# A change to a kernel

A Trainium2 kernel in raw Bass. Each change is traced through the code before it is run; then its result is given, and at the end why.

## The inputs

The reference program's inputs, by name, type and shape:

~~~text
L0_attn_x: float32 [4, 1024, 256]
L0_attn_mask: bool [512, 512]
L0_attn_Wq: float32 [256, 256]
L0_attn_Wk: float32 [256, 256]
L0_attn_Wv: float32 [256, 256]
L0_attn_Wout: float32 [256, 256]
L0_ffn_gate_w: float32 [10, 256]
L0_ffn_gate_b: float32 [10]
L0_ffn_expert_w: float32 [8, 256, 256]
L0_ffn_expert_b: float32 [8, 256]
L1_attn_Wq: float32 [256, 256]
L1_attn_Wk: float32 [16, 256]
L1_attn_Wv: float32 [16, 256]
L1_ffn_w_freq_real: float32 [256, 256]
L1_ffn_w_freq_imag: float32 [256, 256]
L1_ffn_bias: float32 [256]
~~~

## The kernel

This version passes the check below. Parts that the changes do not touch are left out, as marked.

~~~python
from contextlib import ExitStack
import numpy as np
import concourse.bass as bass
from concourse import mybir
F32 = mybir.dt.float32
BF16 = mybir.dt.bfloat16
U32 = mybir.dt.uint32
F32R = mybir.dt.float32r
ALU = mybir.AluOpType
ACT = mybir.ActivationFunctionType
AX = mybir.AxisListType
P = 128
B, S, D, H = 4, 1024, 256, 16
DH = D // H
KC = D // P
TILES = B * S // P
CHUNK = 4
CHUNKS = TILES // CHUNK
CT = CHUNK * P
HG = 4
GROUPS = B * H // HG
GF = HG * DH
HALVES = 2 * GROUPS
HQ = S // 2
KT = S // P
QT = HQ // P
PARTS = 2
Q_PARTS = (0, 0, 1)
K_PARTS = (0, 1, 0)
ROWS = len(Q_PARTS) * DH
ROW_TILE = 64
HPS = HG // 2
VW = 32
BLOCK = 32
EXPERTS, NULLS = 8, 2
GATES = EXPERTS + NULLS
# ... lines 37 to 39 left out
def ge(engine, semaphore, value):
    if isinstance(value, int) and value <= 0:
        return
    engine.wait_ge(semaphore, value)
# ... lines 44 to 49 left out
    def __init__(self, engine, semaphore):
        self.engine, self.semaphore, self.base, self.count = engine, semaphore, 0, 0
# ... lines 52 to 55 left out
def chunk_loop(engine, body, first, last=CHUNKS - 1, chain=None, per_chunk=0):
    lead, loops = 1, (CHUNKS - 4) // 2
    for c in range(first, lead):
        body(0, c)
    before = chain.count if chain else 0
    with engine.Fori(0, loops) as J:
        if chain:
            chain.base, chain.count = J * (2 * per_chunk), before
        body(J, lead)
        body(J, lead + 1)
        assert not chain or chain.count == before + 2 * per_chunk, (chain.count, before)
    if chain:
        chain.base = (loops - 1) * 2 * per_chunk
    for c in range(lead + 2 * loops, last + 1):
        body(0, c)
def on(J, u, by=0):
    return not isinstance(J, int) or 0 <= u + by < CHUNKS
class Memory:
    def __init__(self, nc, ctx):
        def sb(name, shape, dt=F32):
            return ctx.enter_context(nc.sbuf_tensor(name, shape, dt))
        self.x = sb("x_res", [P, TILES, D])
        self.z = sb("z_res", [P, GROUPS, KT, GF])
        self.v = sb("v_res", [P, GROUPS, KT, GF])
        self.mean = sb("mean_first", [P, TILES])
        self.rstd = sb("rstd_first", [P, TILES])
        self.q_stack = sb("q_stack", [P, 4, HPS, HQ], F32R)
        self.k_stack = sb("k_stack", [P, 2, HPS, S], F32R)
        self.v_group = sb("v_group", [P, 2, KT, HG, VW])
        self.scratch = sb("scratch", [P, SCRATCH])
        self.ident = sb("ident", [P, P])
        self.wout = sb("wout", [P, KC, D])
        self.wq1 = sb("wq1", [P, KC, D])
        self.wk1 = sb("wk1", [P, KC, DH])
        self.wv1 = sb("wv1", [P, KC, DH])
        self.gate_w = sb("gate_w_sb", [P, KC, GATES])
        self.gate_b = sb("gate_b_sb", [P, GATES])
        self.expert_w = sb("expert_w_sb", [P, KC, EXPERTS, D])
        self.expert_b = sb("expert_b_sb", [EXPERTS, D])
        self.index = sb("index_row", [P, EXPERTS])
        self.fold = sb("fold", [P, KC, D])
        self.eps = sb("eps_col", [P, CHUNK])
        self.minus_half = sb("minus_half", [P, CHUNK])
        self.minus_one = sb("minus_one", [P, CHUNK])
        self.per_word = sb("per_word", [P, CHUNK])
        self.zeros = sb("zeros", [P, BLOCK])
        self.minus_max = sb("minus_max", [P, 2, BLOCK])
        self.psum = ctx.enter_context(nc.psum_tensor("psum", [P, 8, 512], F32))
class Loads:
    def __init__(self, nc, ctx):
        def sem(name):
            return ctx.enter_context(nc.semaphore(name))
        self.x_first = [sem("x_loaded0"), sem("x_loaded1")]
        self.x_rest = sem("x_loaded_rest")
        self.projection, self.dft, self.rest = sem("proj_w_loaded"), sem("dft_loaded"), sem("rest_loaded")
        self.ones_set, self.ones_stored = sem("ones_set"), sem("ones_stored")
        self.n_projection = self.n_rest = 0
        self.n_dft = 16 * 5
# ... lines 114 to 117 left out
def setup(nc, m, io, loads, ones_dram):
    with ExitStack() as ctx:
        block = ctx.enter_context(nc.Block())
        @block.sync
        def _(sp):
            for c in range(2):
                load_x(sp, m, io, c, loads.x_first[c])
            sp.wait_ge(loads.ones_set, 1)
            sp.dma_start(ones_dram, m.k_stack[ROWS:ROWS + PARTS, :, :, :].bitcast(F32).rearrange(
                "s g h t -> s (g h t)")).then_inc(loads.ones_stored, 16)
        @block.scalar
        def _(act):
            act.dma_start(m.ident[:, :], io["ident"]).then_inc(loads.projection, 16)
            for dst, name in ((m.wq0, "wq0"), (m.wk0, "wk0"), (m.wv0, "wv0")):
                act.dma_start(dst[:, :, :], chunked(io[name])).then_inc(loads.projection, 16)
            loads.n_projection = 16 * 4
        @block.vector
        def _(dve):
# ... lines 136 to 141 left out
            dve.memset(m.k_stack[32:64, :, :, :].bitcast(F32), 1.0).then_inc(loads.ones_set, 1)
        @block.gpsimd
        def _(pool):
            pool.memset(m.k_stack[96:128, :, :, :].bitcast(F32), 1.0)
def load_x(sp, m, io, c, semaphore):
    x_view = io["x"].rearrange("(t p) d -> p t d", p=P)
    sp.dma_start(m.x[:, c * CHUNK:(c + 1) * CHUNK, :], x_view[:, c * CHUNK:(c + 1) * CHUNK, :]).then_inc(semaphore, 16)
def load_later_weights(sp, m, io, loads):
    rest = [(m.gate_b[:, :], io["gate_b"]),
            (m.index[:, :], io["index"]), (m.expert_b[:, :], io["expert_b"])]
    for dst, name in ((m.wout, "wout"), (m.wq1, "wq1"), (m.wk1, "wk1"), (m.wv1, "wv1"), (m.gate_w, "gate_w")):
        rest.append((dst[:, :, :], chunked(io[name])))
    experts = io["expert_w"].rearrange("e (c p) n -> p c e n", p=P)
    rest += [(m.expert_w[:, c, :, :], experts[:, c, :, :]) for c in range(KC)]
    for dst, src in rest:
        sp.dma_start(dst, src).then_inc(loads.rest, 16)
        loads.n_rest += 16
def load_filter(sp, m, io, loads):
    for dst, name in zip(dft_views(m), ("dft_cos", "dft_sin", "dft_minus_cos", "w_real", "w_imag")):
        sp.dma_start(dst, chunked(io[name])).then_inc(loads.dft, 16)
class Stacks:
    EARLY_HALVES = 2
    def __init__(self, nc, ctx, m, layer, q_dram, k_dram):
        self.m, self.shared, self.q_dram, self.k_dram = m, layer == 1, q_dram, k_dram
        self.q_loaded = [ctx.enter_context(nc.semaphore(f"q_loaded{i}_{layer}")) for i in range(4)]
        self.k_loaded = [ctx.enter_context(nc.semaphore(f"k_loaded{i}_{layer}")) for i in range(2)]
        self.ones_loaded = ctx.enter_context(nc.semaphore(f"ones_loaded_{layer}"))
        self.stored = [ctx.enter_context(nc.semaphore(f"{name}_stored_{layer}")) for name in "qk"]
# ... lines 170 to 172 left out
    def load_q(self, sp, J, r):
        slot, qh = r % 4, r % 2
        src = self.of_group(self.q_dram, 2 * J + r // 2)[:, :, :, :, qh * HQ:(qh + 1) * HQ]
        for side in range(2):
            for j, part in enumerate(Q_PARTS):
                at = side * ROW_TILE + j * DH
                sp.dma_start(self.m.q_stack[at:at + DH, slot, :, :].bitcast(F32),
                             src[:, part, side, :, :]).then_inc(self.q_loaded[slot], 16)
    def load_k(self, sp, J, r):
        slot = r % 2
        if self.shared:
            b = (2 * J + r) // (GROUPS // B)
            src = self.k_dram[bass.ds(b, 1), :, :, :].rearrange("o s (h d) t -> d (o s) h t", h=1)
        else:
            src = self.of_group(self.k_dram, 2 * J + r)
        for side in range(2):
            for j, part in enumerate(K_PARTS):
                if self.shared:
                    one = src[:, part, :, :].to_broadcast([DH, HPS, S])
                else:
# ... lines 193 to 209 stand in the diff
    xt_full, xt_ready = sem("xt_full"), sem("xt_ready")
    v_full, v_copied = sem("v_full"), sem("v_copied")
    full = [sem("q_full"), sem("k_full")]
    high = [sem("q_high"), sem("k_high")]
    low = [sem("q_low"), sem("k_low")]
    stored = stacks.stored
# ... lines 216 to 218 left out
    W = CHUNK * D
# ... lines 220 to 222 left out
    parts = [cut((2 + i * PARTS) * W, W * PARTS).bitcast(F32R).rearrange(
# ... lines 224 to 226 left out
    var = ctx.enter_context(nc.sbuf_tensor(f"var_{layer}", [P, CHUNK], F32))
    rstd = ctx.enter_context(nc.sbuf_tensor(f"rstd_{layer}", [P, 2, CHUNK], F32))
    dve_chain, pool_chain = Chain(nc.vector, dve_steps), Chain(nc.gpsimd, pool_steps)
    EARLY = 2 if shared else 0
# ... lines 231 to 236 left out
    def sync(sp):
        def body(J, u):
            if not on(J, u):
                return
            c, _, b, qh = at(J, u)
            for i, dram in enumerate((stacks.q_dram, stacks.k_dram)):
                sp.wait_ge(low[i], c + 1)
                dst = dram[bass.ds(b, 1), :, :, qh * CT:(qh + 1) * CT]
                if i == 1 and shared:
                    sp.dma_start(dst.rearrange("o s r t -> r (o s) t"),
                                 parts[i][0:KR, :, 0, :].bitcast(F32)).then_inc(stored[i], 16)
# ... lines 248 to 253 stand in the diff
                stacks.load_q(sp, 0, 0)
                stacks.load_k(sp, 0, 0)
            if isinstance(c, int) and c == CHUNKS - 2:
                stacks.load_q(sp, 0, 1)
        if loads:
            for c in range(2, CHUNKS):
                load_x(sp, m, io, c, loads.x_rest)
            load_later_weights(sp, m, io, loads)
        if shared:
            for side in range(2):
# ... lines 264 to 270 stand in the diff
    def gpsimd(pool, part="rest"):
        def body(J, u):
            if not on(J, u, 2):
                return
            c, nxt = 2 * J + u, u % 2
            pool.wait_ge(stats_ready, c + 3)
            pool_chain.then(pool.tensor_tensor(var[:, :], mv[:, nxt, :, 1], m.eps[:, :], ALU.add))
            pool.tensor_tensor(rstd[:, nxt, :], var[:, :], m.minus_half[:, :], ALU.pow).then_inc(rstd_ready, 1)
# ... lines 279 to 291 stand in the diff
                dve.wait_ge(rstd_ready, c + 2)
                ge(dve, xt_ready, c)
                for t in range(CHUNK):
                    ins = dve.tensor_scalar(xln[nxt][:, t, :], m.x[:, bass.ds((c + 1) * CHUNK + t, 1), :],
                                            mv[:, nxt, t, 0:1], rstd[:, nxt, t:t + 1], ALU.subtract, ALU.mult)
                ins.then_inc(xln_ready, 1)
# ... lines 298 to 303 stand in the diff
                    dve.wait_ge(sem, n)
                if loads and not isinstance(J, int):
                    dve.wait_ge(loads.x_rest, 16 * (CHUNKS - 2))
                for t in range(CHUNK):
                    ins = dve.bn_stats(bn[:, t, :], m.x[:, bass.ds((c + 2) * CHUNK + t, 1), :])
                dve_chain.then(ins, bare=True)
# ... lines 310 to 326 stand in the diff
            ge(act, stored[i], 16 * c)
            r = slice(0, rows[i])
            act.copy(parts[i][r, 0, 0:blocks[i], :], in_psum(i)).then_inc(high[i], 1)
        def body(J, u):
            c, par, b, qh = at(J, u)
            if on(J, u):
                take_high(0, c)
                take_high(1, c)
            if on(J, u, 1):
                act.wait_ge(xt_full, c + 2)
                ge(act, v_full, c)
                act.copy(xt[(u + 1) % 2], m.psum[:, XT_BANK:XT_BANK + 2, :]).then_inc(xt_ready, 1)
# ... lines 339 to 355 stand in the diff
            if on(J, u):
                pe.wait_ge(xt_ready, c + 1)
# ... lines 358 to 388 stand in the diff
            def _(pool):
                gpsimd(pool)
            @block.tensor
            def _(pe):
                tensor(pe)
            @block.scalar
            def _(act):
                scalar(act)
            @block.vector
            def _(dve):
                vector(dve)
            @block.sync
# ... lines 401 to 432 stand in the diff
        FOLD_BANK = S_BANK + 2
        def fold_step(pe, k):
            which, j, i, kc = k // 8, k // 4 % 2, k // 2 % 2, k % 2
            pairs = (((w_real, cos), (w_imag, sin)), ((w_real, sin), (w_imag, minus_cos)), ((a_t, cos), (nb_t, sin)))
            left, right = pairs[which][i]
            if k == 0:
                pe.wait_ge(loads.dft, loads.n_dft)
                pe.wait_ge(item_done, starts[HALVES - 1])
            if k == 8:
                pe.wait_ge(scaled, 1)
            if k == 16:
                pe.wait_ge(item_done, starts[HALVES - 1])
# ... lines 445 to 450 left out
        for where, count in zip(DRAIN, (1, 2, 1, 2, 2, 0, 1, 1, 1, 1, 2, 2) if loads else (0, 1, 1, 1, 1, 1, 1, 1, 1, 0, 0, 0)):
            FOLDS[where] = range(at + (0 if loads else 16), at + count + (0 if loads else 16))
            at += count
        def fold_copy(act, i):
            dst, scale = ((a_t, 1.0 / D), (nb_t, 1.0 / D), (m.fold[:, :, :], 1.0))[i]
# ... lines 456 to 462 left out
        def items(n):
            out = []
            for s in range(KT):
                second = s < KT // 2
                half = n + 1 if second else n + 2
                if 0 <= half < HALVES:
                    out += [(s, "unit", SIDE * side + QT * second + s % QT) for side in range(2)]
                if s == 2 and 0 <= n - 1 < HALVES:
# ... lines 471 to 476 stand in the diff
        starts, k = {}, 0
        for n in range(FIRST, LAST + 1):
            starts[n] = k
            k += len(items(n))
        FULL = len(items(LOOP_FROM))
        def start_of(J, r, per=PER):
# ... lines 483 to 489 stand in the diff
                if chain:
                    chain.base, chain.count = J * (per * per_period), before
                for r in range(LOOP_FROM, LOOP_FROM + per):
                    period(J, r)
                assert not chain or chain.count == before + per * per_period
            if chain:
                chain.base = (loops - 1) * per * per_period
            for n in range(LOOP_FROM + per * loops, LAST + 1):
                period(0, n)
# ... lines 499 to 502 left out
        def out_at(r):
            return [i for i, it in enumerate(items(r)) if it[1] == "out"][0]
        block = ctx.enter_context(nc.Block())
        @block.sync
        def _(sp):
            def period(J, r):
# ... lines 509 to 518 stand in the diff
                if not static or stacks.EARLY_HALVES <= n + 3 < HALVES:
                    stacks.load_q(sp, J, r + 3)
                if r % 2 == 0 and (not static or (n >= 2 and n // 2 + 1 < GROUPS)):
# ... lines 522 to 538 stand in the diff
        @block.gpsimd
        def _(pool):
            def v_copy(J, g):
                if shared:
                    b = (2 * J + g) // (GROUPS // B)
                    src = m.v[:, bass.ds(b * (GROUPS // B), 1), :, 0:DH].rearrange("p o t (h d) -> p (o t) h d", h=1)
                    src = src.to_broadcast([P, KT, HG, DH])
                else:
                    src = m.v[:, bass.ds(2 * J + g, 1), :, :].rearrange("p o t (h d) -> p (o t) h d", h=HG)
                pool.tensor_copy(m.v_group[:, g % 2, :, :, 0:DH], src).then_inc(v_ready, 1)
            def period(J, r):
                n = PER * J + r
                static = isinstance(J, int)
                if r % 2 == 0 and (not static or (n >= 2 and n // 2 + 1 < GROUPS)):
                    pool.wait_ge(pv_done, n * KT)
                    v_copy(J, r // 2 + 1)
# ... lines 555 to 566 stand in the diff
                loop(pool, period)
# ... lines 568 to 574 stand in the diff
                c, stage = FRONT_AT[n]
                if stage == 0:
                    done = GROUPS // B * 2 * (c // 2) + 2 * (GROUPS // B) - 1 + c % 2
                    pool.wait_ge(item_done, starts[done] + out_at(done) + 1)
                nxt["gpsimd"](pool, "front", c, stage)
            nxt["gpsimd"](pool, "early")
        @block.tensor
        def _(pe):
            def unit_half(J, unit, index, slot, half_r, kh):
                side, pair, t = unit // SIDE, unit // QT % HPS, unit % QT
                if kh == 0:
                    ge(pe, item_done, index - 1)
                if unit == 0 and kh == 0:
                    pe.wait_ge(q_loaded[half_r % 4], 96 * (J + half_r // 4 + 1))
                    pe.wait_ge(k_loaded[half_r // 2 % 2], 96 * (J + half_r // 4 + 1))
# ... lines 590 to 594 left out
                if kh == 1:
                    ins.then_inc(item_full, 1)
            def out_item(J, r, index, slot, half_r):
# ... lines 598 to 602 left out
                ins.then_inc(item_full, 1)
            def pv(J, r, s):
                n = PER * J + r
                pe.wait_ge(exp_done, n * (KT * HG) + HG * (s + 1))
# ... lines 607 to 614 left out
            def st(J, r, s, at):
                n = PER * J + r
                i, h = s * HG + at, HEAD_AT[at]
                if shared and r == 0 and i == 0:
                    pe.wait_ge(stacks.ones_loaded, 32)
                if i == 0:
                    pe.wait_ge(max_loaded[r % 2], MAX_LOADS * (2 * J + r // 2 + 1))
                bank, depth = st_ring(r, i)
                last = i - depth if i >= depth or depth > ST_BANKS else {0: -2, 1: -1, 2: -3}[i]
                if r == HALVES - 2 and i == KT * HG // 2:
                    pe.wait_ge(item_done, starts[HALVES - 1])
                ge(pe, exp_done, n * (KT * HG) + last + 1)
                rows = slice(h % 2 * ROW_TILE, h % 2 * ROW_TILE + ROWS + PARTS)
                pe.matmul(m.psum[:, bank, :],
                          m.k_stack[rows, r // 2 % 2, h // 2, s * P:(s + 1) * P],
                          m.q_stack[rows, r % 4, h // 2, :], start=True, stop=True).then_inc(st_full, 1)
            def fill(J, r, s, units, half_r):
                for _, _, unit, index, slot in units:
                    for kh in range(2):
                        unit_half(J, unit, index, slot, half_r, kh)
# ... lines 635 to 638 left out
            def period(J, r):
                on = 0 <= r < HALVES
                todo = ring(J, r)
                for s in range(KT):
# ... lines 643 to 647 left out
                    for side in range(2 if on else 0):
                        for kh in range(2):
                            if units:
                                _, _, unit, index, slot = units[side]
# ... lines 652 to 664 left out
                    if not shared and r == HALVES - 1 and s == 4:
                        assert starts[r] % 2 == 0
                        pe.wait_ge(item_done, starts[r] + 1)
# ... lines 668 to 672 left out
        def _(act):
            TURNS = 2
            def take_out(J, r):
                n = TURNS * J + r
                act.wait_ge(pv_done, n * KT)
                if not (isinstance(J, int) and n - 3 < 0):
                    act.wait_ge(item_done, start_of(J, r, TURNS) - 2 * FULL + out_at(LOOP_FROM) + 1
                                if not isinstance(J, int) else starts[n - 2] + out_at(n - 2) + 1)
                act.copy(zt[(r - 1) % 2], m.psum[:, PV_BANK, :]).then_inc(zt_ready, 1)
            def period(J, r):
# ... lines 683 to 689 left out
                for s in range(KT):
                    ge(act, pv_done, n * KT + s - P_SLOTS + 1)
                    for at, h in enumerate(HEAD_AT):
                        i = s * HG + at
                        act.wait_ge(st_full, n * (KT * HG) + i + 1)
# ... lines 695 to 699 left out
                        fold_copy(act, 0)
                    if shared and r == HALVES - 1 and s == 6:
                        fold_copy(act, 2)
                    if not shared and r == HALVES - 1 and s == 5:
                        nxt["scalar"](act, "turned")
                if not shared and r == HALVES - 1:
# ... lines 706 to 711 stand in the diff
            chain = Chain(dve, dve_steps)
            def period(J, r):
                if not shared and r == HALVES:
                    nxt["vector"](dve, "early")
                for s, kind, unit, index, slot in ring(J, r):
                    banks = m.psum[:, S_BANK + 2 * slot:S_BANK + 2 * slot + 2, :]
                    dve.wait_ge(item_full, index + 1)
                    if kind == "unit":
                        par = (r + 1 if s < KT // 2 else r + 2) % 2
                        n = PER * J + r
                        dve.tensor_reduce(m.minus_max[:, par, unit:unit + 1], banks, AX.XY, ALU.max,
                                          negate=True).then_inc(item_done, 1)
# ... lines 724 to 730 stand in the diff
                        chain.then(dve.reciprocal(inverse[:, par, :], sums[:, :, DH]))
                        qh = (r - 1) % 2
                        g = 2 * J + (r - 1) // 2
                        dst = m.z[:, bass.ds(g, 1), qh * QT:(qh + 1) * QT, :].rearrange(
                            "p o t (h d) -> p (o t h) d", d=DH)
                        inv = inverse[:, par, :].rearrange("p (g o) -> p g o", o=1).to_broadcast([P, UNITS, DH])
                        dve.tensor_tensor(dst, sums[:, :, 0:DH], inv, ALU.mult).then_inc(item_done, 1)
                if shared and r == HALVES - 1:
                    dve.wait_ge(item_done, starts[r] + out_at(r) + 1)
                    nxt["vector"](dve, "early")
            loop(dve, period, chain, 1)
def mixture(nc, m, ctx):
    ZT_BANK, U_BANK, XT_BANK, GATE_BANK, E_BANK = 0, 1, 2, 3, 4
    PAIRS = TILES // 2
    SETS = EXPERTS // 2
    W = 2 * D
    NEXT_AT = {PAIRS - 2: -2, PAIRS - 1: -1}
    GATE_STEP = 16
    def sem(name):
        return ctx.enter_context(nc.semaphore(f"mix_{name}"))
# ... lines 751 to 781 left out
    def sb(name, shape):
        words = int(np.prod(shape[1:]))
# ... lines 784 to 797 left out
    index, real, kept, share = (sb(name, [P, 2, 2]) for name in ("index", "real", "kept", "share"))
# ... lines 799 to 802 left out
    dve_chain, pool_chain = Chain(nc.vector, dve_steps), Chain(nc.gpsimd, pool_steps)
# ... lines 804 to 807 left out
    def loop(engine, body, first, chain=None, per_pair=0):
        lead, loops = 2, (PAIRS - 6) // 2
        for p in range(first, lead):
            body(0, p)
        before = chain.count if chain else 0
        with engine.Fori(lead // 2, lead // 2 + loops) as J:
            if chain:
                chain.base, chain.count = (J - lead // 2) * (2 * per_pair), before
            body(J, 0)
            body(J, 1)
            assert not chain or chain.count == before + 2 * per_pair, (chain.count, before)
        if chain:
            chain.base = (loops - 1) * 2 * per_pair
        for p in range(lead + 2 * loops, PAIRS + 1):
            body(0, p)
    def on(J, r, by):
        return not isinstance(J, int) or 0 <= r + by < PAIRS
    def gpsimd(pool, part="rest", follow=None):
        def take_rstd(k, stats, ready, count):
            pool.wait_ge(stats, count)
# ... lines 828 to 832 left out
        def body(J, r):
            p = 2 * J + r
            if on(J, r, -1):
                take_rstd(1, y_stats, y_rstd, p)
            if on(J, r, 3):
                pair = p + 3
                b, qt = pair // (KT // 2), pair % (KT // 2) * 2
                ge(pool, zt_full, pair - 1)
                for t in range(2):
                    src = m.z[:, bass.ds(b * (GROUPS // B), GROUPS // B), bass.ds(qt + t, 1), :]
                    ins = pool.tensor_copy(zs[(r + 3) % 2][:, t, :].rearrange("p (g n) -> p g n", g=GROUPS // B),
                                           src.rearrange("p g o n -> p g (o n)"))
                ins.then_inc(zs_ready, 1)
            if on(J, r, 2):
                take_rstd(0, u_stats, u_rstd, p + 3)
            if on(J, r, 2):
                x_pair = m.x[:, bass.ds(2 * p + 4, 2), :]
                ge_bare(pool, u_normal, p + 3)
                pool.tensor_tensor(x_pair, x_pair, un, ALU.add).then_inc(u_added, 1)
                take_rstd(2, x1_stats, x1_rstd, p + 3)
            if on(J, r, -1):
                pool.wait_ge(y_normal, p)
                last = m.x[:, bass.ds(2 * (p - 1), 2), :]
                pool.tensor_tensor(last, last, yn, ALU.add).then_inc(y_added, 1)
            if isinstance(J, int) and p in NEXT_AT:
                follow["gpsimd"](pool, NEXT_AT[p])
# ... lines 859 to 863 left out
    def tensor(pe, part="rest"):
# ... lines 865 to 947 left out
    def scalar(act, part="rest"):
# ... lines 949 to 1018 left out
    def vector(dve, part="rest", follow=None):
# ... lines 1020 to 1022 left out
        def statistics(k, src, done):
            dve.bn_stats(bn[k][:, 0, :], src(0))
            step(dve.bn_stats(bn[k][:, 1, :], src(1)), bare=True)
            dve.bn_aggr(mv[k][:, 0, :], bn[k][:, 0, :])
            dve.bn_aggr(mv[k][:, 1, :], bn[k][:, 1, :]).then_inc(done, 1)
# ... lines 1028 to 1136 left out
def spectral(nc, m, ctx, io, out):
    XT_BANK, Y_BANK = 0, 4
    FRONTS = CHUNKS - 2
    LOW_ROW = 32
    G = GROUPS // B
    def sem(name):
        return ctx.enter_context(nc.semaphore(f"spec_{name}"))
# ... lines 1144 to 1147 left out
    res_ready, stored = sem("res_ready"), sem("stored")
    bias_cleared, bias_loaded = sem("bias_cleared"), sem("bias_loaded")
    dve_steps, pool_steps = sem("dve_steps"), sem("pool_steps")
    W = CHUNK * D
# ... lines 1152 to 1179 left out
    dve_chain, pool_chain = Chain(nc.vector, dve_steps), Chain(nc.gpsimd, pool_steps)
# ... lines 1181 to 1184 left out
    def gpsimd(pool, part="rest", c=None, stage=None):
# ... lines 1186 to 1283 left out
    def scalar(act):
        def copy_xt(c):
            act.wait_ge(xt_full, c + 1)
            ge(act, y_full, c - 1)
            act.copy(xt[c % 2], m.psum[:, XT_BANK + 2 * (c % 2):XT_BANK + 2 * (c % 2) + 2, :]).then_inc(xt_ready, 1)
# ... lines 1289 to 1302 left out
    def vector(dve, part="rest"):
        def statistics(k, par, src, done):
            for t in range(CHUNK):
                ins = dve.bn_stats(bn[k][:, par, t, :], src(t))
            dve_chain.then(ins)
            for t in range(CHUNK):
                ins = dve.bn_aggr(mv[k][:, par, t, :], bn[k][:, par, t, :])
            ins.then_inc(done, 1)
# ... lines 1311 to 1326 left out
        def y_part(c):
            dve.wait_ge(y_full, c + 1)
            bank = Y_BANK + 2 * (c % 2)
            statistics(2, c % 2, lambda t: m.psum[:, bank + t // 2, (t % 2) * D:(t % 2 + 1) * D], y_stats)
        def add(c):
            dve.wait_ge(y_normal, c + 1)
            dve.tensor_tensor(x_chunk(c), x_chunk(c), yn[c % 2], ALU.add).then_inc(res_ready, 1)
# ... lines 1334 to 1347 left out
    def sync(sp, part="rest"):
        if part == "bias":
            sp.wait_ge(bias_cleared, 1)
            for row in (0, LOW_ROW):
                sp.dma_start(bias[row:row + 1, :], io["bias"]).then_inc(bias_loaded, 16)
            return
        out_view = out.rearrange("(c t p) d -> c p t d", p=P, t=CHUNK)
        for c in range(CHUNKS):
            sp.wait_ge(res_ready, c + 1)
            sp.dma_start(out_view[c], x_chunk(c)).then_inc(stored, 16)
        sp.wait_ge(stored, 16 * CHUNKS)
    def run():
        with nc.Block() as block:
            @block.gpsimd
            def _(pool):
                gpsimd(pool)
            @block.tensor
            def _(pe):
                tensor(pe)
            @block.scalar
            def _(act):
                scalar(act)
            @block.vector
            def _(dve):
                vector(dve)
            @block.sync
            def _(sp):
                sync(sp)
    return {"gpsimd": gpsimd, "vector": vector, "sync": sync, "run": run}
def build(nc, io, out):
    q_dram = [nc.dram_tensor(f"q_parts{i}", [B, PARTS, D, S], F32).ap() for i in range(2)]
    k_dram = [nc.dram_tensor("k_parts0", [B, PARTS, D, S], F32).ap(),
              nc.dram_tensor("k_parts1", [B, PARTS, DH, S], F32).ap()]
    ones_dram = nc.dram_tensor("ones_rows", [PARTS, 2 * HPS * S], F32).ap()
    max_dram = nc.dram_tensor("max_parts", [2, PARTS, P, BLOCK], F32).ap()
    with ExitStack() as ctx:
# ... lines 1384 to 1402 stand in the diff
    angle = 2.0 * np.pi * (np.outer(n, n) % D) / D
    return {
        "dft_cos": np.cos(angle).astype(np.float32),
        "dft_sin": np.sin(angle).astype(np.float32),
        "dft_minus_cos": (-np.cos(angle)).astype(np.float32),
        "ident": np.eye(P, dtype=np.float32),
        "index": np.broadcast_to(np.arange(EXPERTS, dtype=np.float32), (P, EXPERTS)).copy(),
    }
def kernel(L0_attn_x, L0_attn_mask, L0_attn_Wq, L0_attn_Wk, L0_attn_Wv, L0_attn_Wout, L0_ffn_gate_w, L0_ffn_gate_b,
# ... lines 1412 to 1426 left out
    feed, io = {}, {}
    for name, a in arrays.items():
        a = np.ascontiguousarray(a)
        feed[f"in_{name}"] = a
        io[name] = nc.dram_tensor(f"in_{name}", a.shape, mybir.dt.from_np(a.dtype), kind="ExternalInput").ap()
# ... lines 1432 to 1435 left out
~~~

## The check

Each version is built for the chip and then run in the instruction-level simulator with its race detector on. The run must end, and the outputs must be finite and agree with the reference within bounds. A version can fail by a data race, a semaphore race, a deadlock, NaN or inf, wrong values, a read of memory that it has not written, or a refusal by the build. The simulator fills memory that was never written with NaN and refuses most reads of bytes that still belong to an earlier tile.

## Change 1, to the kernel above

~~~diff
--- before.py
+++ after.py
@@ -193,17 +193,60 @@
                     one = src[:, part, side, :, :]
                 at = side * ROW_TILE + j * DH
                 sp.dma_start(self.m.k_stack[at:at + DH, slot, :, :].bitcast(F32), one).then_inc(self.k_loaded[slot], 16)
+class Maxima:
+    UNITS = HG * QT
+    SIDE = UNITS // 2
+    LOADS = 16 * 2 * PARTS
+    def __init__(self, nc, ctx, m, layer, max_dram):
+        def sem(name):
+            return ctx.enter_context(nc.semaphore(f"{name}_{layer}"))
+        self.m, self.dram = m, max_dram
+        self.item_full, self.item_done = sem("item_full"), sem("item_done")
+        self.loaded = [sem(f"max_loaded{i}") for i in range(2)]
+        self.turned, self.high, self.split, self.stored = (
+            sem("max_turned"), sem("max_high"), sem("max_split"), sem("max_stored"))
+        self.words = ctx.enter_context(nc.sbuf_tensor(f"turned_{layer}", [P, 2, BLOCK], F32))
+        self.parts = ctx.enter_context(nc.sbuf_tensor(f"max_parts_{layer}", [P, 2, PARTS, BLOCK], F32R))
+    def split_parts(self, pool, par, count):
+        pool.wait_ge(self.turned, count)
+        new = self.words[:, par, :]
+        high, low = (self.parts[:, par, i, :] for i in range(PARTS))
+        pool.tensor_tensor(high, new, self.m.zeros[:, :], ALU.add).then_inc(self.high, 1)
+        pool.wait_ge(self.high, count)
+        pool.tensor_tensor(low, new, high.bitcast(F32), ALU.subtract).then_inc(self.split, 1)
+    def through_dram(self, sp, par, slot, count):
+        sp.wait_ge(self.split, count)
+        sp.dma_start(self.dram[par, :, :, :].rearrange("s k c -> k s c"),
+                     self.parts[:, par, :, :].bitcast(F32)).then_inc(self.stored, 16)
+        sp.wait_ge(self.stored, 16 * count)
+        for side in (1, 0):
+            for part in range(PARTS):
+                row = side * ROW_TILE + ROWS + part
+                dst = self.m.q_stack[row:row + 1, slot, :, :].bitcast(F32)
+                src = self.dram[par, part, :, :].rearrange("(b u) c -> u b c", u=BLOCK)
+                sp.dma_start(dst.rearrange("o h (t b c) -> o (h t) b c", t=QT, c=BLOCK),
+                             src[side * self.SIDE:(side + 1) * self.SIDE, :, :]).then_inc(self.loaded[par], 16)
 def dft_views(m):
     flat = m.v[:, :, :, :].rearrange("p g t n -> p (g t n)")
     W = KC * D
     return [flat[:, i * W:(i + 1) * W].rearrange("p (c n) -> p c n", c=KC) for i in (10, 11, 12, 13, 14, 15, 13)]
-def projection(nc, m, ctx, layer, stacks, io, loads=None, ones_dram=None):
+def projection(nc, m, ctx, layer, stacks, maxima, io, loads=None, ones_dram=None):
     shared = layer == 1
     wq, wk, wv = (m.wq1, m.wk1, m.wv1) if shared else (m.wq0, m.wk0, m.wv0)
     KB = 1 if shared else KC
     KR = DH if shared else P
     VN = DH if shared else D
-    XT_BANK, Q_BANK, K_BANK, V_BANK = 0, 2, 4, 6
+    XT_BANK, Q_BANK, K_BANK, V_BANK = (2, 4, 6, 7) if shared else (0, 2, 4, 6)
+    FILL_FROM, FILL_PER = 4, 6
+    def fill_unit(i):
+        half, k = i // maxima.UNITS, i % maxima.UNITS
+        return half, maxima.SIDE * (k % 2) + k // 2
+    def loop(engine, body, first, chain=None, per_chunk=0):
+        if not shared:
+            chunk_loop(engine, body, first, chain=chain, per_chunk=per_chunk)
+            return
+        for c in range(first, CHUNKS):
+            body(0, c)
     def sem(name):
         return ctx.enter_context(nc.semaphore(f"{name}_{layer}"))
     stats_ready, rstd_ready, xln_ready = sem("stats_ready"), sem("rstd_ready"), sem("xln_ready")
@@ -248,6 +291,20 @@
                 else:
                     sp.dma_start(dst.rearrange("o s (c r) t -> r (o s c) t", r=P),
                                  parts[i][:, :, :, :].rearrange("p s c t -> p (s c) t").bitcast(F32)).then_inc(stored[i], 16)
+            if shared:
+                if c == 2:
+                    for i in range(2):
+                        sp.wait_ge(stored[i], 16 * 2)
+                    stacks.load_q(sp, 0, 0)
+                    stacks.load_k(sp, 0, 0)
+                if c == 3:
+                    stacks.load_q(sp, 0, 1)
+                if c == 5:
+                    stacks.load_q(sp, 0, 2)
+                    stacks.load_k(sp, 0, 1)
+                if c == CHUNKS - 2:
+                    maxima.through_dram(sp, 0, 0, 1)
+                return
             if isinstance(c, int) and c == CHUNKS - 3:
                 for i in range(2):
                     sp.wait_ge(stored[i], 16 * (CHUNKS - 2))
@@ -264,7 +321,7 @@
                 row = side * ROW_TILE + ROWS
                 sp.dma_start(m.k_stack[row:row + PARTS, :, :, :].bitcast(F32).rearrange("s g h t -> s (g h t)"),
                              ones_dram).then_inc(stacks.ones_loaded, 16)
-        chunk_loop(sp, body, 0)
+        loop(sp, body, 0)
         if loads:
             sp.wait_ge(loads.rest, loads.n_rest)
             sp.wait_ge(loads.ones_stored, 16)
@@ -279,13 +336,15 @@
         if part != "rest":
             body(0, part)
             return
-        chunk_loop(pool, body, EARLY - 2, chain=pool_chain, per_chunk=1)
+        loop(pool, body, EARLY - 2, chain=pool_chain, per_chunk=1)
+        if shared:
+            maxima.split_parts(pool, 0, 1)
         if loads:
             pool.memset(m.v_group[:, :, :, :, :], 0.0).then_inc(presets, 1)
             pool.wait_ge(presets, 1)
             pool.memset(m.v_group[:, :, :, :, DH:DH + 1], 1.0).then_inc(presets, 1)
     def vector(dve, part="rest"):
-        def body(J, u):
+        def normal(J, u):
             c = 2 * J + u
             if on(J, u, 1):
                 nxt = (u + 1) % 2
@@ -298,6 +357,8 @@
                 if not shared:
                     dve.tensor_copy(m.mean[:, bass.ds((c + 1) * CHUNK, CHUNK)], mv[:, nxt, :, 0])
                     dve.tensor_copy(m.rstd[:, bass.ds((c + 1) * CHUNK, CHUNK)], rstd[:, nxt, :])
+        def statistics(J, u):
+            c = 2 * J + u
             if on(J, u, 2):
                 if loads and isinstance(J, int):
                     sem, n = (loads.x_first[c + 2], 16) if c + 2 < 2 else (loads.x_rest, 16 * (CHUNKS - 2))
@@ -310,17 +371,42 @@
                 for t in range(CHUNK):
                     ins = dve.bn_aggr(mv[:, u % 2, t, :], bn[:, t, :])
                 ins.then_inc(stats_ready, 1)
-            if not on(J, u):
-                return
-            for i in range(2):
+        def take_low(J, u, i):
+            c = 2 * J + u
+            if on(J, u):
                 r = slice(0, rows[i])
                 dve.wait_ge(high[i], c + 1)
                 dve.tensor_tensor(parts[i][r, 1, 0:blocks[i], :], in_psum(i),
                                   parts[i][r, 0, 0:blocks[i], :].bitcast(F32), ALU.subtract).then_inc(low[i], 1)
+        def reduce(c, *places):
+            if not shared or c < FILL_FROM:
+                return
+            for place in places:
+                index = FILL_PER * (c - FILL_FROM) + place
+                half, unit = fill_unit(index)
+                dve.wait_ge(maxima.item_full, index + 1)
+                dve.tensor_reduce(m.minus_max[:, half, unit:unit + 1], m.psum[:, 0:2, :], AX.XY, ALU.max,
+                                  negate=True).then_inc(maxima.item_done, 1)
+                if index == maxima.UNITS - 1:
+                    dve.wait_ge(maxima.item_done, index + 1)
+                    dve.transpose(maxima.words[:, 0, :], m.minus_max[:, 0, :]).then_inc(maxima.turned, 1)
+        def body(J, u):
+            c = 2 * J + u
+            normal(J, u)
+            if not shared:
+                statistics(J, u)
+            reduce(c, 0, 1)
+            take_low(J, u, 0)
+            reduce(c, 2)
+            take_low(J, u, 1)
+            reduce(c, 3)
+            if shared:
+                statistics(J, u)
+            reduce(c, 4, 5)
         if part != "rest":
             body(0, part)
             return
-        chunk_loop(dve, body, EARLY - 2, chain=dve_chain, per_chunk=1)
+        loop(dve, body, EARLY - 2, chain=dve_chain, per_chunk=1)
     def scalar(act):
         def take_high(i, c):
             act.wait_ge(full[i], c + 1)
@@ -339,17 +425,33 @@
             if not on(J, u):
                 return
             act.wait_ge(v_full, c + 1)
+            if shared:
+                v_new = m.psum[:, V_BANK, 0:CHUNK * VN].rearrange("p (t n) -> p t n", n=VN)
+                dst = m.v[:, bass.ds(b * (GROUPS // B), 1), qh * CHUNK:(qh + 1) * CHUNK, 0:DH]
+                act.copy(dst.rearrange("p o t n -> p (o t) n"), v_new).then_inc(v_copied, 1)
+                return
             v_new = m.psum[:, V_BANK:V_BANK + 2, :].rearrange("p b (t n) -> p (b t) n", n=D)
-            if shared:
-                dst = m.v[:, bass.ds(b * (GROUPS // B), 1), qh * CHUNK:(qh + 1) * CHUNK, 0:DH]
-                act.copy(dst.rearrange("p o t n -> p (o t) n"), v_new[:, :, 0:DH]).then_inc(v_copied, 1)
-                return
             for hg in range(GROUPS // B):
                 dst = m.v[:, bass.ds(b * (GROUPS // B) + hg, 1), qh * CHUNK:(qh + 1) * CHUNK, :]
                 ins = act.copy(dst.rearrange("p o t n -> p (o t) n"), v_new[:, :, hg * GF:(hg + 1) * GF])
             ins.then_inc(v_copied, 1)
-        chunk_loop(act, body, -1)
+        loop(act, body, -1)
     def tensor(pe):
+        def fill(c, place):
+            if not shared or c < FILL_FROM:
+                return
+            index = FILL_PER * (c - FILL_FROM) + place
+            half, unit = fill_unit(index)
+            side, pair, t = unit // maxima.SIDE, unit // QT % HPS, unit % QT
+            ge(pe, maxima.item_done, index)
+            if unit == 0:
+                pe.wait_ge(stacks.q_loaded[half], 96)
+                pe.wait_ge(stacks.k_loaded[0], 96)
+            rows_of = slice(side * ROW_TILE, side * ROW_TILE + ROWS)
+            for kh in range(2):
+                ins = pe.matmul(m.psum[:, kh, :], m.q_stack[rows_of, half, pair, t * P:(t + 1) * P],
+                                m.k_stack[rows_of, 0, pair, kh * 512:(kh + 1) * 512], start=True, stop=True)
+            ins.then_inc(maxima.item_full, 1)
         def body(J, u):
             c, par, _, _ = at(J, u)
             nxt = (u + 1) % 2
@@ -358,31 +460,41 @@
                 for i, w in enumerate((wq, wk)):
                     ge(pe, low[i], c)
                     for blk in range(blocks[i]):
+                        if blk:
+                            fill(c, 0)
                         for k in range(KC):
                             ins = pe.matmul(m.psum[0:rows[i], banks[i] + blk, :],
                                             w[:, k, blk * P:blk * P + rows[i]], xt[par][:, k, :],
                                             start=(k == 0), stop=(k == KC - 1))
                     ins.then_inc(full[i], 1)
+                    fill(c, 1 + i)
             if on(J, u, 1):
                 pe.wait_ge(xln_ready, c + 2)
                 ge(pe, xt_ready, c + 1)
                 for t in range(CHUNK):
+                    if t == CHUNK // 2:
+                        fill(c, 3)
                     for k in range(KC):
                         ins = pe.transpose(m.psum[:, XT_BANK + k, t * P:(t + 1) * P],
                                            xln[nxt][:, t, k * P:(k + 1) * P], m.ident[:, :])
                 ins.then_inc(xt_full, 1)
             if not on(J, u):
                 return
+            if shared and c == CHUNKS - 1:
+                fill(c, 3)
+            fill(c, 4)
             ge(pe, v_copied, c)
             for t in range(CHUNK):
                 for k in range(KC):
-                    ins = pe.matmul(m.psum[:, V_BANK + t // 2, (t % 2) * D:(t % 2) * D + VN],
+                    bank, at_word = (V_BANK, t * VN) if shared else (V_BANK + t // 2, (t % 2) * D)
+                    ins = pe.matmul(m.psum[:, bank, at_word:at_word + VN],
                                     xt[par][:, k, t * P:(t + 1) * P], wv[:, k, :],
                                     start=(k == 0), stop=(k == KC - 1))
             ins.then_inc(v_full, 1)
+            fill(c, 5)
         if loads:
             pe.wait_ge(loads.projection, loads.n_projection)
-        chunk_loop(pe, body, -1)
+        loop(pe, body, -1)
     def run():
         with nc.Block() as block:
             @block.gpsimd
@@ -401,32 +513,26 @@
             def _(sp):
                 sync(sp)
     return {"gpsimd": gpsimd, "vector": vector, "run": run}
-def attention(nc, m, layer, stacks, nxt, max_dram, loads=None, io=None):
+def attention(nc, m, layer, stacks, nxt, maxima, loads=None, io=None):
     shared = layer == 1
     S_BANK, ST_BANK, ST_BANKS, PV_BANK = 0, 4, 3, 7
     P_SLOTS = 4
-    UNITS = HG * QT
-    SIDE = UNITS // 2
-    MAX_LOADS = 16 * 2 * PARTS
+    UNITS, SIDE, MAX_LOADS = Maxima.UNITS, Maxima.SIDE, Maxima.LOADS
     HEAD_AT = (1, 3, 0, 2)
     with ExitStack() as ctx:
         def sem(name):
             return ctx.enter_context(nc.semaphore(f"{name}_{layer}"))
         q_loaded, k_loaded = stacks.q_loaded, stacks.k_loaded
         v_ready = sem("v_ready")
-        item_full, item_done = sem("item_full"), sem("item_done")
-        max_loaded = [sem(f"max_loaded{i}") for i in range(2)]
+        item_full, item_done = maxima.item_full, maxima.item_done
+        max_loaded, max_turned, max_split = maxima.loaded, maxima.turned, maxima.split
         st_full, exp_done, pv_done = sem("st_full"), sem("exp_done"), sem("pv_done")
         zt_ready = sem("zt_ready")
         dve_steps = sem("dve_steps_att")
-        max_turned, max_high, max_split = sem("max_turned"), sem("max_high"), sem("max_split")
-        max_stored = sem("max_stored")
         probs = [m.scratch[:, i * HG * HQ:(i + 1) * HG * HQ].rearrange("p (h q) -> p h q", h=HG)
                  for i in range(P_SLOTS)]
         off = P_SLOTS * HG * HQ
         zt = [m.scratch[:, off + i * HQ:off + (i + 1) * HQ] for i in range(2)]
-        turned = ctx.enter_context(nc.sbuf_tensor(f"turned_{layer}", [P, 2, BLOCK], F32))
-        max_parts = ctx.enter_context(nc.sbuf_tensor(f"max_parts_{layer}", [P, 2, PARTS, BLOCK], F32R))
         inverse = ctx.enter_context(nc.sbuf_tensor(f"inverse_{layer}", [P, 2, UNITS], F32))
         transforms, scaled, folded = sem("transforms"), sem("scaled"), sem("folded")
         cos, sin, minus_cos, w_real, w_imag, a_t, nb_t = dft_views(m)
@@ -471,6 +577,7 @@
                     out.append((s, "out", None))
             return out
         FIRST, LAST = -2, HALVES
+        BEGIN = 0 if shared else FIRST
         FRONT_AT = {first + i: (c, i) for c, first in enumerate((8, 11, 16, 19, 24, 27)) for i in range(3)}
         LOOP_FROM, PER = 1, 4
         LOOPS = (HALVES - 2 - LOOP_FROM) // PER
@@ -483,7 +590,7 @@
             return starts[r] if isinstance(J, int) else J * (per * FULL) + starts[r]
         def loop(engine, period, chain=None, per_period=0, per=PER):
             loops = LOOPS * PER // per
-            for n in range(FIRST, LOOP_FROM):
+            for n in range(BEGIN, LOOP_FROM):
                 period(0, n)
             before = chain.count if chain else 0
             with engine.Fori(0, loops) as J:
@@ -509,10 +616,11 @@
                 n = PER * J + r
                 static = isinstance(J, int)
                 ge(sp, st_full, n * KT * HG)
-                if r == FIRST:
-                    stacks.load_k(sp, 0, 1)
+                if r == BEGIN:
                     if shared:
                         nxt["sync"](sp, "bias")
+                    else:
+                        stacks.load_k(sp, 0, 1)
                 if loads and r == HALVES - 3:
                     sp.wait_ge(v_ready, GROUPS)
                     load_filter(sp, m, io, loads)
@@ -522,17 +630,7 @@
                     stacks.load_k(sp, J, r // 2 + 1)
                 if not static or 0 <= n + 1 < HALVES:
                     par = (r + 1) % 2
-                    sp.wait_ge(max_split, n + 2)
-                    sp.dma_start(max_dram[par, :, :, :].rearrange("s k c -> k s c"),
-                                 max_parts[:, par, :, :].bitcast(F32)).then_inc(max_stored, 16)
-                    sp.wait_ge(max_stored, 16 * (n + 2))
-                    for side in (1, 0):
-                        for part in range(PARTS):
-                            row = side * ROW_TILE + ROWS + part
-                            dst = m.q_stack[row:row + 1, (r + 1) % 4, :, :].bitcast(F32)
-                            src = max_dram[par, part, :, :].rearrange("(b u) c -> u b c", u=BLOCK)
-                            sp.dma_start(dst.rearrange("o h (t b c) -> o (h t) b c", t=QT, c=BLOCK),
-                                         src[side * SIDE:(side + 1) * SIDE, :, :]).then_inc(max_loaded[par], 16)
+                    maxima.through_dram(sp, par, (r + 1) % 4, n + 2)
             for i in range(2):
                 sp.wait_ge(stacks.stored[i], 16 * CHUNKS)
             loop(sp, period)
@@ -555,12 +653,7 @@
                 if not static or 0 <= n + 1 < HALVES:
                     par = (r + 1) % 2
                     ge(pool, max_loaded[par], MAX_LOADS * (2 * J + (r + 1) // 2))
-                    pool.wait_ge(max_turned, n + 2)
-                    new = turned[:, par, :]
-                    high, low = (max_parts[:, par, i, :] for i in range(PARTS))
-                    pool.tensor_tensor(high, new, m.zeros[:, :], ALU.add).then_inc(max_high, 1)
-                    pool.wait_ge(max_high, n + 2)
-                    pool.tensor_tensor(low, new, high.bitcast(F32), ALU.subtract).then_inc(max_split, 1)
+                    maxima.split_parts(pool, par, n + 2)
             v_copy(0, 0)
             v_copy(0, 1)
             if not shared:
@@ -568,7 +661,7 @@
                 nxt["gpsimd"](pool, "early")
                 return
             nxt["gpsimd"](pool, "bias")
-            for n in range(FIRST, LAST + 1):
+            for n in range(BEGIN, LAST + 1):
                 period(0, n)
                 if n not in FRONT_AT:
                     continue
@@ -706,6 +799,8 @@
                     nxt["scalar"](act, "u")
                     nxt["scalar"](act, "weights")
                     fold_copy(act, 1)
+            for i in range(2):
+                act.wait_ge(stacks.stored[i], 16 * CHUNKS)
             loop(act, period, per=TURNS)
         @block.vector
         def _(dve):
@@ -724,7 +819,7 @@
                         if unit == UNITS - 1:
                             dve.wait_ge(item_done, index + 1)
                             ge(dve, max_split, n)
-                            dve.transpose(turned[:, par, :], m.minus_max[:, par, :]).then_inc(max_turned, 1)
+                            dve.transpose(maxima.words[:, par, :], m.minus_max[:, par, :]).then_inc(max_turned, 1)
                     else:
                         sums = banks[:, 0, :].rearrange("p (g w) -> p g w", w=VW)
                         par = (r - 1) % 2
@@ -1384,19 +1479,20 @@
         m = Memory(nc, ctx)
         loads = Loads(nc, ctx)
         stacks = [Stacks(nc, ctx, m, layer, q_dram[layer], k_dram[layer]) for layer in range(2)]
+        maxima = [Maxima(nc, ctx, m, layer, max_dram) for layer in range(2)]
         with ExitStack() as phase_ctx:
             first_weights(nc, m, phase_ctx)
             setup(nc, m, io, loads, ones_dram)
-            projection(nc, m, phase_ctx, 0, stacks[0], io, loads)["run"]()
+            projection(nc, m, phase_ctx, 0, stacks[0], maxima[0], io, loads)["run"]()
         with ExitStack() as phase_ctx:
             experts = mixture(nc, m, phase_ctx)
-            attention(nc, m, 0, stacks[0], experts, max_dram, loads, io)
-            second = projection(nc, m, phase_ctx, 1, stacks[1], io, ones_dram=ones_dram)
+            attention(nc, m, 0, stacks[0], experts, maxima[0], loads, io)
+            second = projection(nc, m, phase_ctx, 1, stacks[1], maxima[1], io, ones_dram=ones_dram)
             experts["run"](second)
             second["run"]()
         with ExitStack() as phase_ctx:
             last = spectral(nc, m, phase_ctx, io, out)
-            attention(nc, m, 1, stacks[1], last, max_dram)
+            attention(nc, m, 1, stacks[1], last, maxima[1])
             last["run"]()
 def constants():
     n = np.arange(D)
~~~

### Trace

Step 1. The hunks in order.
- New class `Maxima` holds `item_full`, `item_done`, `loaded`, `turned`, `high`, `split`, `stored`, and buffers `words` and `parts`, one set per layer.
- `projection`: banks become (2, 4, 6, 7) for layer 1. It gains `fill_unit` and a static `loop`.
- sync: layer 1 issues q and k loads at c = 2, 3, 5 and `through_dram` at c = 6.
- gpsimd: static loop, then `split_parts(pool, 0, 1)`.
- vector: body split into `normal`, `statistics`, `take_low`, `reduce`, with statistics later for layer 1.
- scalar: the layer 1 V copy reads bank 7.
- tensor: `fill` at six places per chunk into banks 0 and 1. V lands in bank 7.
- `attention`: uses `maxima`; `BEGIN` is 0 for layer 1; the first k load is dropped there; ACT waits on `stacks.stored`.
- `build`: creates and passes both `Maxima`.

Step 2. Do the skipped periods equal the filled units? Here `CHUNKS` = 8, `UNITS` = 16, `SIDE` = 8, `QT` = 4, `HALVES` = 32. `items(-2)` gives half 0 at s = 4..7: units 0, 8, 1, 9, 2, 10, 3, 11. `items(-1)` gives half 0 units 4, 12 up to 7, 15, then half 1 units 0, 8 up to 3, 11. That makes 24 items. The fill does 6 per chunk for c = 4..7, also 24, and `SIDE * (k % 2) + k // 2` gives 0, 8, 1, 9 in the same order. `starts` still counts from `FIRST`, so `starts[0]` = 24, and period 0 waits for `item_full` 25, which continues the semaphore exactly.

Step 3. Are all six places issued once per chunk? For layer 1 Q has two blocks, so place 0 comes at `if blk:`. K has one block (`KB` = 1), so place 0 is not repeated. Places 1 and 2 follow Q and K. Place 3 is in the transposes for c = 4..6 and in `c == CHUNKS - 1` for c = 7. Places 4 and 5 surround V. The order is 0..5, matching DVE's reduces. `blocks` is assigned in a left-out line, but `0:blocks[i]` with `KR = DH` agrees with this reading.

Step 4. PSUM. Q is in 4-5, K in 6, V in 7, XT in 2-3, fills in 0-1. A fill is preceded by `ge(pe, maxima.item_done, index)`, so every earlier reduce of banks 0-1 has ended. DVE waits `item_full >= index + 1`, attached to the second matmul; matmuls complete in order. V groups in bank 7 occupy words t*16 and run one after another, each with its own start and stop. The Trainium skill's PSUM page warns that a start clears bits over a whole bank and quadrant; no other group is open in bank 7 then, and finished data stays. Width is 64 words, and ACT reads `0:CHUNK * VN`, also 64. V reuse waits `v_copied >= c`. `in_psum` is not printed; it is presumed to follow `banks`.

Step 5. Can PE, DVE and ACT lock each other? Take c = 4. PE: Q block 0, fill 0, Q block 1, `full[0]`, fill 1 (needs reduce 0), K, `full[1]`, fill 2 (needs reduce 1). DVE: `normal` needs `xt_ready` 4 and `rstd_ready` 6, both from earlier chunks; then reduces 0 and 1. `take_low` 0 needs `high[0]`, which follows `full[0]`, already given before fill 1. Reduce 2 follows fill 2. Fill 3 needs reduce 2, fill 4 needs reduce 3, which follows `take_low` 1, and `full[1]` came before fill 2. ACT takes both highs before it waits for `xt_full`, so no circle. Fill 5 needs reduce 4, after statistics. Statistics(c) gives `stats_ready` c+3, pool gives `rstd_ready` c+3, which normal(c+1) awaits. The chain is closed for c = 7 too, where statistics is empty.

Step 6. The moved statistics: is `bn` or `mv` overwritten early? Statistics(c) writes `mv` for chunk c+2; its slot was last read by normal(c-1) on the same engine and by pool before `rstd_ready`. normal(c) waits `rstd_ready >= c+2`, which implies the aggregation of statistics(c-1) finished, so `bn` is free. Mixture's calls with part -2 and -1 still reach statistics for chunks 0 and 1, with `on` false for the low parts. `Chain` with base 0 simply counts on.

Step 7. Sync loads. At c = 2 the store of chunk 2 may be in flight with the same `stored[i]`; does `wait_ge(stored[i], 32)` then prove chunks 0 and 1? `low[i] >= 3` follows ACT's `high`, which ACT gave only after `ge(act, stored[i], 16 * 2)` passed, when only two stores had been issued. So both had landed before the third was issued. Batch 0 (chunks 0, 1) is all that groups 0 and 1 need: `b = 1 // 4` = 0. q loads cover slots 0, 1, 2 and k slots 0, 1, each 6 DMAs = 96. The `unit == 0` waits at index 0 and index 16 ask 96 of `q_loaded[0]` and `q_loaded[1]`; period 0's half 2 asks 96 of `q_loaded[2]` and `k_loaded[1]`. Period 0 then loads r + 3 = 3. None is loaded twice or missed, since n = -1 and -2 are gone and `load_k` is in the else branch.

Step 8. Maxima of half 0. Index 15 is c = 6, place 3. DVE waits `item_done` 16 and transposes; `turned` = 1. Columns 16..31 of `minus_max` are read as before the change; their preset is not among the printed lines. Pool leaves its loop after chunk c = 5's work, whose `stats_ready` 8 comes from statistics(5), before reduce(6). It then splits; sync at c = 6 has already stored chunk 6, so ACT's `stored >= 112` for c = 7 can be met while sync waits for `split`. No circle.

Step 9. Later counts: period 0 uses `n + 2` = 2 for `turned`, `split`, `stored` (32); `loaded[1]` from 0; period 1 waits `loaded[0] >= 64` before rewriting `parts[0]`. PE's first `st` waits `max_loaded[0]` 64 and `ones_loaded` 32. These continue from projection's single pass. Fills read rows 0..47 or 64..111, while the maxima rows are 48-49 and 112-113, disjoint.

Step 10. Does attention overwrite stores still in flight? Formerly the first exp depended on maxima sent after sync's `stored` wait. Now `loaded[0]` can precede the store of chunk 7, which reads `parts` in `scratch`. ACT writes `probs` there. The added `act.wait_ge(stacks.stored[i], 16 * CHUNKS)` stands before `loop(act, ...)`, so that hole is shut. Pool's `v_copy` writes `v_group`, another buffer.

Step 11. Space and semaphores. One layer's `words` plus `parts` is 256 + 512 bytes; during attention the growth is 768 bytes per partition. `SCRATCH` and the mixture buffers are left out, so the total cannot be formed. Eight semaphores per layer are held longer, 16 in all; the printed ones suggest ample room. Names carry the layer and do not clash.

Step 12. Operands: `fill` uses 48 rows starting at 0 or 64, F32R on both sides, output one bank of 512 fp32. Reduce input `[P, 2, 512]` in PSUM, output a column. All have legal engines and memories.

Step 13. Weighing: no fault emerged. The riskiest new access is ACT's first write to `scratch` beside projection's last stores, closed by the ACT wait of step 10; next is the fill's reuse of banks 0-1, closed by `ge(pe, maxima.item_done, index)`. What remains is unseen space and left-out lines. The forecast is that the check is met.

Verdict before the run: it passes the check (chance of passing: 84 in 100).

### Result

The version passed the check. It also gave the right result on a Trainium2 chip.

## Why change 1 passed

A near version failed with a data race:

~~~text
RaceCondition: Single-core race (core 0)
WRITE(scratch) without proper synchronization with prior op READ(scratch) that updates q_stored_1 to 128, but this WRITE only waited on q_stored_1 >= 112. The prior op is SDMA packets on HWDGE queue of SP (qSPDynamicHW) engines 0,1,2,3,4,5,6,7,8,9,10,11,12,13,14,15 (#539 on engine 0).
Prior Instruction I-7348 :  SP DMACopy wait:S[q_low_1]>=8 out=[dt.float32@q_parts1_set+1573376:[[1024, 128], [131072, 4], [1, 512]]] in=[dt.float32@scratch_set+2048:[[9216, 128], [512, 4], [1, 512]]] queue=qSPDynamicHW mode=Copy oob_is_err=True cce_op=AluOpType.bypass single_packet=False ant_dge_precooked=True  update:S[q_stored_1]+=16
[cut]
~~~

From that version to this one:

~~~diff
--- before.py
+++ after.py
@@ -800,4 +800,6 @@
                     nxt["scalar"](act, "weights")
                     fold_copy(act, 1)
+            for i in range(2):
+                act.wait_ge(stacks.stored[i], 16 * CHUNKS)
             loop(act, period, per=TURNS)
         @block.vector
~~~

The easiest place to break is the first ACT write of layer 1 attention into `probs[1]`, in `m.scratch`. There `probs[1]` covers words 2048 to 4095, the words that `parts[0]` uses for the Q store. Half 0's maxima used to be sent inside attention, behind sync's `sp.wait_ge(stacks.stored[i], 16 * CHUNKS)`. Now `maxima.through_dram(sp, 0, 0, 1)` runs at `c == CHUNKS - 2`, before chunk 7's store is issued. So PE can compute scores, and ACT can start its exponentials, while that store still reads `parts[0]`.

ACT's strongest earlier knowledge is `ge(act, stored[i], 16 * c)` with c = 7, which is 112. The near version reports exactly this: a WRITE of scratch knew only `q_stored_1 >= 112`, while I-7348, which waits for `q_low_1 >= 8` and reads scratch at +2048, brings the semaphore to 128. The message does not name the writer; it is likely the ACT exponential into `probs[1]`.

The two versions differ only by `act.wait_ge(stacks.stored[i], 16 * CHUNKS)` for both stores, before `loop(act, ...)`. It asks for 128. The rule is that an engine may overwrite an SBUF source only once it is ordered after the end of the DMA that reads it, here by a wait for that DMA's full increment. The message shows it, and the Trainium skill's DMA page says that only the full count marks completion.

The trace in hindsight. The forecast was right. Step 10 decided it: it saw that `loaded[0]` can now precede chunk 7's store, and closed the hole with the ACT wait, the very lines missing from the near version. The recount gives 24 filled units, `starts[0]` = 24, index 15 at c = 6 place 3, and 16 * 7 = 112 against 16 * 8 = 128. Step 3 (`blocks`), step 4 (`in_psum`), step 8 (the preset of `minus_max`) and step 11 (space) rested on left-out lines or a guess; the pass settles that the build finds room and that no unwritten column is read. It also bears out the fill order and bank reuse in steps 4 and 5.

To carry over. When work is moved ahead of a phase's last stores, check each engine that writes the reused source buffer for its own path to the full completion count, since a wait on the issuing queue protects only what depends on later work of that queue.
